# A change to a kernel

A Trainium2 kernel in raw Bass. Each change is traced through the code before it is run; then its result is given, and at the end why.

## The inputs

From the reference program:

~~~python
kernel_name = 'mk_hybrid_d2_jaxref_r8_174a96'
~~~

The reference program's inputs, by name, type and shape:

~~~text
L0_attn_a_x: float32 [2, 1024, 128]
L0_attn_a_Wq: float32 [1024, 128]
L0_attn_a_Wk: float32 [256, 128]
L0_attn_a_Wv: float32 [256, 128]
L0_attn_a_Wo: float32 [128, 1024]
L0_attn_a_qA: float32 [8, 128]
L0_attn_a_qB: float32 [1024, 8]
L0_attn_a_kA: float32 [8, 128]
L0_attn_a_kB: float32 [256, 8]
L0_attn_a_vA: float32 [8, 128]
L0_attn_a_vB: float32 [256, 8]
L0_attn_a_oA: float32 [8, 1024]
L0_attn_a_oB: float32 [128, 8]
L0_attn_b_Wq: float32 [128, 128]
L0_attn_b_bq: float32 [128]
L0_attn_b_Wk: float32 [128, 128]
L0_attn_b_bk: float32 [128]
L0_attn_b_Wv: float32 [128, 128]
L0_attn_b_bv: float32 [128]
L0_attn_b_Wo: float32 [128, 128]
L0_attn_b_bo: float32 [128]
L0_ffn_gate_query: float32 [16, 128]
L0_ffn_log_temp: float32 []
L0_ffn_w1: float32 [16, 128, 512]
L0_ffn_b1: float32 [16, 512]
L0_ffn_w2: float32 [16, 512, 128]
L0_ffn_b2: float32 [16, 128]
L1_attn_a_Wq: float32 [128, 128]
L1_attn_a_Wk: float32 [128, 128]
L1_attn_a_Wv: float32 [128, 128]
L1_attn_a_Wo: float32 [128, 128]
L1_attn_b_time_decay: float32 [128]
L1_attn_b_time_first: float32 [128]
L1_attn_b_time_mix_k: float32 [1, 1, 128]
L1_attn_b_time_mix_v: float32 [1, 1, 128]
L1_attn_b_time_mix_r: float32 [1, 1, 128]
L1_attn_b_W_key: float32 [128, 128]
L1_attn_b_W_value: float32 [128, 128]
L1_attn_b_W_receptance: float32 [128, 128]
L1_attn_b_W_output: float32 [128, 128]
L1_ffn_ln1_w: float32 [128]
L1_ffn_c_attn_w: float32 [128, 384]
L1_ffn_c_proj_w: float32 [128, 128]
L1_ffn_ln2_w: float32 [128]
L1_ffn_router_w: float32 [128, 8]
L1_ffn_w1: float32 [128, 2048]
L1_ffn_w2: float32 [2048, 128]
~~~

## The kernel

This version passes the check below. Parts that the changes do not touch are left out, as marked.

~~~python
from contextlib import ExitStack, contextmanager
import concourse.bass as bass
from concourse import mybir
import numpy as np
F32 = mybir.dt.float32
U32 = mybir.dt.uint32
BF16 = mybir.dt.bfloat16
F32R = mybir.dt.float32r
ALU = mybir.AluOpType
ACT = mybir.ActivationFunctionType
AX = mybir.AxisListType.X
P = 128
B, T = 2, 1024
NT = T // P
TT = B * NT
N = B * T
HALF = 512
MASKED = -1.0e30
NQ, NKV, HD, RANK = 16, 4, 64, 8
# ... lines 20 to 26 left out
EXP_AND_LN = 6
# ... lines 28 to 39 left out
def phase(S, n_sems):
    sems = S.pool[:n_sems]
    with S.nc.Block() as block:
        yield block, sems
    nums = [s.num for s in sems]
    S.nc.multi_engine_barrier(list(S.nc.engines), sems_to_clear=range(min(nums), max(nums) + 1))
class Chain:
    def __init__(self, eng, sem):
        self.eng, self.sem, self.n = eng, sem, 0
    def mark(self, ins):
        self.n += 1
        ins.then_inc(self.sem, 1)
        return self.n
    def wait(self):
        self.eng.wait_ge(self.sem, self.n)
    def link(self, ins):
        self.mark(ins)
        self.wait()
def layer_norm(S, src, loads=(), casts=()):
    with phase(S, 10) as (block, (dve_done, var_ready, std_ready, xn_ready, tp_ready, tp_read, src_landed, constants_landed, landed,
# ... lines 60 to 62 left out
            def _(sp):
                for n, (to, at) in enumerate(loads):
                    sp.dma_start(to, at).then_inc((src_landed, constants_landed, landed)[min(n, 2)], 16)
                sp.wait_ge(src_landed, 16)
                sp.wait_ge(constants_landed, 16)
                sp.wait_ge(landed, 16 * (len(loads) - 2))
        @block.vector
        def _(dve):
            ch = Chain(dve, dve_done)
            if loads:
                dve.wait_ge(src_landed, 16)
            for t in range(TT):
                ch.mark(dve.bn_stats(S.stats[:, t, :], src[:, t, :]))
            ch.wait()
            for t in range(TT):
                ch.mark(dve.bn_aggr(S.mv[:, t, :], S.stats[:, t, :]))
            ch.wait()
            dve.tensor_scalar(S.rstd[:, 0, :], S.mv[:, :, 1], 1e-5, None, ALU.add).then_inc(var_ready, 1)
            dve.wait_ge(std_ready, 1)
            ch.link(dve.reciprocal(S.rstd[:, 0, :], S.rstd[:, 0, :]))
            for t in range(TT):
                dve.tensor_scalar(S.XN[:, t, :], src[:, t, :], S.mv[:, t, 0:1], S.rstd[:, 0, t:t + 1],
                                  ALU.subtract, ALU.mult).then_inc(xn_ready, 1)
            if loads:
                dve.wait_ge(constants_landed, 16)
            for to, at in casts:
                dve.tensor_copy(to, at).then_inc(cast, 1)
        @block.tensor
        def _(pe):
            if loads:
                pe.wait_ge(constants_landed, 16)
            for g in range(TT // 4):
                pe.wait_ge(xn_ready, 4 * g + 4)
                if g >= 2:
                    pe.wait_ge(tp_read, g - 1)
                for k in range(4):
                    t = pe.transpose(S.PS[:, g % 2, k * P:(k + 1) * P], S.XN[:, 4 * g + k, :], S.ident[:])
                t.then_inc(tp_ready, 1)
        @block.scalar
        def _(act):
            act.wait_ge(var_ready, 1)
            act.activation(S.rstd[:, 0, :], S.rstd[:, 0, :], ACT.Sqrt).then_inc(std_ready, 1)
            for g in range(TT // 4):
                act.wait_ge(tp_ready, g + 1)
                act.activation(S.XTf[:, g * HALF:(g + 1) * HALF], S.PS[:, g % 2, :], ACT.Copy).then_inc(tp_read, 1)
class Unit:
    def __init__(self, chains, dst, bias=None, add_scale=None, rows=P, func=None, scale=None,
                 row_bias=None):
        self.chains, self.dst, self.bias, self.add_scale, self.rows = chains, dst, bias, add_scale, rows
        self.func, self.scale, self.row_bias = func, scale, row_bias
def products(S, units):
    on_dve = [u.add_scale is not None or u.row_bias is not None or (n % 2 == 0 and u.func is None) for n, u in enumerate(units)]
    before = [sum(on_dve[:n + 1]) for n in range(len(units))]
    def used(u):
        return max(sl.stop for sl, _ in u.chains)
    with phase(S, 3) as (block, (bank_ready, dve_read, act_read)):
        @block.tensor
        def _(pe):
            for n, u in enumerate(units):
                if n >= 4:
                    if on_dve[n - 4]:
                        pe.wait_ge(dve_read, before[n - 4])
                    else:
                        pe.wait_ge(act_read, n - 3 - before[n - 4])
                for sl, chain in u.chains:
                    for i, (lhsT, rhs) in enumerate(chain):
                        m = pe.matmul(S.PS[0:u.rows, n % 4, sl], lhsT, rhs, start=i == 0, stop=i == len(chain) - 1)
                m.then_inc(bank_ready, 1)
        @block.vector
        def _(dve):
            for n, u in enumerate(units):
                if not on_dve[n]:
                    continue
                dve.wait_ge(bank_ready, n + 1)
                bank = S.PS[0:u.rows, n % 4, 0:used(u)]
                if u.add_scale is not None:
                    dve.scalar_tensor_tensor(u.dst, bank, u.add_scale, u.dst, ALU.mult, ALU.add).then_inc(dve_read, 1)
                elif u.row_bias is not None:
                    dve.tensor_tensor(u.dst.rearrange("p (t c) -> p t c", c=P), bank.rearrange("p (t c) -> p t c", c=P),
                                      u.row_bias.unsqueeze(1).to_broadcast([P, HALF // P, P]), ALU.add).then_inc(dve_read, 1)
                elif u.scale is not None:
                    dve.tensor_scalar(u.dst, bank, u.scale, None, ALU.mult).then_inc(dve_read, 1)
                elif u.bias is not None:
                    dve.tensor_scalar(u.dst, bank, u.bias, None, ALU.add).then_inc(dve_read, 1)
                else:
                    dve.tensor_copy(u.dst, bank).then_inc(dve_read, 1)
        @block.scalar
        def _(act):
            for n, u in enumerate(units):
                if on_dve[n]:
                    continue
                act.wait_ge(bank_ready, n + 1)
                bank = S.PS[0:u.rows, n % 4, 0:used(u)]
                act.activation(u.dst, bank, u.func or (ACT.Identity if u.bias is not None else ACT.Copy),
                               bias=u.bias if u.bias is not None else 0.0,
                               scale=u.scale if u.scale is not None else 1.0).then_inc(act_read, 1)
def channel_units(S, w, dst, src=None, bias=None, func=None, scale=None):
    src = S.XTf if src is None else src
    return [Unit([(slice(0, HALF), [(w, src[:, n * HALF:(n + 1) * HALF])])], dst[:, n * HALF:(n + 1) * HALF],
                 bias=bias, func=func, scale=scale) for n in range(N // HALF)]
def token_units(S, w, dst, src=None, add_scale=None, bias=None):
# ... lines 164 to 170 left out
def passage(S, src, turn=None, pre=(), add=None, post=None, wcol=None, Y=None, to=None, loads=(), split=None):
    G, PS, eps = TT // 4, S.PS, 1e-5
# ... lines 173 to 179 left out
    before = [sum(on_dve[:n + 1]) for n in range(len(units))]
# ... lines 181 to 184 left out
    to = to or (lambda g: S.XTf[:, g * HALF:(g + 1) * HALF])
    def four(x, g):
# ... lines 187 to 191 left out
    with phase(S, 19) as (block, (in_turned, in_copied, pre_ready, pre_read, stats_done, var_ready, std_ready, rstd_ready, y_done,
# ... lines 193 to 196 left out
            def _(sp):
                for dst, at in loads:
                    sp.dma_start(dst, at).then_inc(landed, 16)
                for i in range(3 if split else 0):
                    for n, w in enumerate((T, keys)):
                        sp.wait_ge(part_done, max(part_no[g, n, i] for g in range(2) if (g, n) in widths))
                        for home in homes(S, 0, n, i, keys, True):
                            sp.dma_start(home.rearrange("d h t -> h d t"), parts[:, n, i, 0:w]).then_inc(stored, 16)
                if loads:
                    sp.wait_ge(landed, 16 * len(loads))
                if split:
                    sp.wait_ge(stored, 16 * 9)
        @block.tensor
        def _(pe):
# ... lines 211 to 216 left out
            def first(g):
# ... lines 218 to 259 left out
        def _(act):
# ... lines 261 to 266 left out
            for g in range(G + 3):
# ... lines 268 to 273 left out
                if 0 <= g - 2 < G:
                    act.wait_ge(tp_ready, g - 1)
                    act.activation(to(g - 2), PS[:, g % 2, :], ACT.Copy, scale=1.0 if wcol is None else wcol).then_inc(tp_read, 1)
                if units and 0 <= g - 3 < G:
                    for n in range(per * (g - 3), per * (g - 2)):
                        if not on_dve[n]:
                            u = units[n]
                            act.wait_ge(post_ready, n + 1)
                            act.activation(u.dst, PS[:, 4 + n % 4, :], ACT.Copy,
                                           scale=u.scale if u.scale is not None else 1.0).then_inc(act_read, 1)
                    for k, n, i in part_order if split else ():
                        if (k, i) in (((0, 0),), ((1, 0), (0, 1)), ((0, 2), (1, 1)), ((1, 2),))[g - 3]:
                            if i == 0:
                                u, m = units[per * k + n], per * k + n
                                act.wait_ge(post_ready, m + 1)
                                act.activation(part(k, n, 0), PS[:, 4 + m % 4, 0:widths[k, n]], ACT.Copy,
                                               scale=u.scale if u.scale is not None else 1.0).then_inc(part_done, 1)
# ... lines 291 to 297 left out
        def _(dve):
            ch = Chain(dve, stats_done)
            for g in range(G + 1):
                if g < G:
                    tiles = range(4 * g, 4 * g + 4)
                    if pre:
                        dve.wait_ge(pre_ready, g + 1)
                        dve.scalar_tensor_tensor(four(src, g), PS[:, 2 + g % 2, :], pre[g].add_scale, four(src, g), ALU.mult,
                                                 ALU.add).then_inc(pre_read, 1)
# ... lines 307 to 311 left out
                    ch.wait()
                    for t in tiles:
                        ch.mark(dve.bn_aggr(S.mv[:, t, :], S.stats[:, t, :]))
                    ch.wait()
                    v = S.mv[:, 4 * g:4 * g + 4, 1]
                    if Y is not None:
                        ch.mark(dve.tensor_scalar(S.rstd[:, 1, 4 * g:4 * g + 4], v, 1 + eps, eps * eps, ALU.mult, ALU.add))
                        ch.wait()
                    dve.tensor_scalar(S.rstd[:, 0, 4 * g:4 * g + 4], v, eps, None, ALU.add).then_inc(var_ready, 1)
                if g >= 1:
# ... lines 322 to 325 left out
                    for t in range(4 * g - 4, 4 * g):
                        dve.tensor_scalar(S.XN[:, t, :], src[:, t, :], S.mv[:, t, 0:1], S.rstd[:, 0 if Y is None else 1, t:t + 1],
                                          ALU.subtract, ALU.mult).then_inc(xn_ready, 1)
            for n, u in enumerate(units):
                if split and n % per == per - 1 and n // per >= 2:
                    for k in [x for x in rest_no if x[0] == n // per - 2]:
                        dve.wait_ge(part_done, part_no[k[0], k[1], 1])
                        dve.tensor_tensor(rest(*k), rest(*k), part(*k, 1), ALU.subtract).then_inc(rest_done, 1)
                if on_dve[n]:
                    dve.wait_ge(post_ready, n + 1)
                    bank = PS[:, 4 + n % 4, :]
                    if divmod(n, per) in widths:
                        dve.wait_ge(part_done, part_no[n // per, n % per, 0])
                        dve.scalar_tensor_tensor(rest(*divmod(n, per)), bank[:, 0:widths[divmod(n, per)]],
                                                 u.scale if u.scale is not None else 1.0, part(*divmod(n, per), 0), ALU.mult,
                                                 ALU.subtract).then_inc(dve_read, 1)
                    elif u.row_bias is not None:
                        dve.tensor_tensor(u.dst.rearrange("p (t c) -> p t c", c=P), bank.rearrange("p (t c) -> p t c", c=P),
                                          u.row_bias.unsqueeze(1).to_broadcast([P, HALF // P, P]), ALU.add).then_inc(dve_read, 1)
# ... lines 345 to 347 left out
        def _(pool):
            for g in range(G if Y is not None else 0):
                pool.wait_ge(rstd_ready, g + 1)
                for t in range(4 * g, 4 * g + 4):
                    pool.tensor_scalar(Y[:, t, :], src[:, t, :], S.mv[:, t, 0:1], S.rstd[:, 0, t:t + 1],
                                       ALU.subtract, ALU.mult).then_inc(y_done, 1)
# ... lines 354 to 374 left out
def side_jobs(ng, nu, nk, use_max, lead):
# ... lines 376 to 379 left out
    if use_max:
        first, second = row_jobs(nk)
# ... lines 382 to 411 left out
def four_heads(S, Q, K, V, AO, nk, tri, use_max, SLOTS):
    units, PS, nu, ng = units_of(nk), S.PS, len(units_of(nk)), B * NH // 4
# ... lines 414 to 419 left out
    first, second = row_jobs(nk)
# ... lines 421 to 435 left out
        side, kt, _ = unit
# ... lines 437 to 446 left out
    with phase(S, 26) as (block, sems):
        (cols_ready, exp_done, masked, pv_done, evicted, job_ready, job_read, split_done, c_split, c_copied,
         summed, part_done, rest_done, zeroed, v_ready, ones_set, stored) = sems[:17]
# ... lines 450 to 459 left out
        def _(sp):
# ... lines 461 to 495 left out
            if use_max:
                for i in range(2):
                    sp.dma_start(S.Kst[64 * i + products_of:64 * i + rows_of_stack, :, :].rearrange("p s (n c) -> p (s n) c", c=P),
                                 S.ones_b[0:3, :].unsqueeze(1).to_broadcast([3, 2 * SLOTS * keys // P, P])).then_inc(ones_set, 16)
# ... lines 500 to 518 left out
        def _(pe):
# ... lines 520 to 543 left out
            def values(U):
# ... lines 545 to 548 left out
                if u == 0 and h0 == 0:
                    pe.wait_ge(v_ready, b + 1)
# ... lines 551 to 662 left out
        def _(act):
# ... lines 664 to 668 left out
            for s in range(1, total + LAG + 2):
# ... lines 670 to 672 left out
                for half in range(1 if U < total and narrow(U) else 2):
                    if U < total:
# ... lines 675 to 680 left out
                        if narrow(U):
                            act.activation(S.Pt[:, U % PBUFS, :, c0:HALF].rearrange("p (h a) c -> p a h c", a=2),
                                           PS[:, bank:bank + 2, 0:2 * (HALF - c0)].rearrange("p a (h c) -> p a h c", h=2),
                                           ACT.Exp).then_inc(exp_done, 1)
                            continue
                        act.activation(S.Pt[:, U % PBUFS, 2 * half:2 * half + 2, c0:HALF], PS[:, bank:bank + 2, c0:HALF], ACT.Exp).then_inc(exp_done, 1)
# ... lines 687 to 689 left out
        def _(pool):
# ... lines 691 to 693 left out
            for b in range(B):
                pool.tensor_copy(S.Vx[:, NT * b:NT * (b + 1), :, 0:HD8], V[:, b].rearrange("p t (h e) -> p t h e", e=HD8)).then_inc(v_ready, 1)
            for U in range(total):
                if use_max and U in second_batch:
                    i = second_batch[U]
                    for n in range(2 if i < 2 else 0):
                        pool.wait_ge(part_done, 2 * i + n + 1)
                        x = chunks[n]
                        pool.tensor_tensor(x, x, S.parts[:, n, i, 0:part_width[n]], ALU.subtract).then_inc(rest_done, 1)
# ... lines 703 to 709 left out
        def _(dve):
            own = Chain(dve, split_done)
# ... lines 712 to 726 left out
            for s, events in enumerate(steps):
# ... lines 728 to 730 left out
                if not use_max and s - 1 in second_batch:
                    i = second_batch[s - 1]
                    for n in range(2):
# ... lines 734 to 737 left out
                        if i < 2:
                            dve.wait_ge(part_done, 2 * i + n + 1)
                            dve.tensor_tensor(chunks[n], chunks[n], part, ALU.subtract).then_inc(rest_done, 1)
                for e in events:
# ... lines 742 to 772 left out
                    else:
# ... lines 774 to 777 left out
                        inv = S.rinv[:, out % 2]
                        dve.reciprocal(inv, bank[:, :, :, HD8]).then_inc(summed, 1)
                        dve.wait_ge(summed, out + 1)
                        t0 = NT * b + 4 * side
# ... lines 782 to 786 left out
        outer, S.ctx = S.ctx, ctx
        SLOTS = 4 if len(units_of(nk)) < 4 else 3
        S.Qst, S.Kst = S.sb("q_stack", [P, 2 * SLOTS, T], BF16), S.sb("k_stack", [P, 2 * SLOTS, P * nk(NT - 1)], BF16)
        S.Vx, S.parts = S.sb("v_ones", [P, TT, NH, 32]), S.sb("parts", [P, 2, 3, T], BF16)
        S.Pt, S.Oc, S.rinv = S.sb("probs", [P, PBUFS, 4, HALF]), S.sb("o_sum", [P, 2, HALF]), S.sb("sum_inv", [P, 2, 4, 4])
        S.nmax, S.cs, S.ct = S.sb("neg_max4", [P, 2, 4, 12]), S.sb("c_split4", [P, 2, 96], BF16), S.sb("c_turned4", [P, 2, P], BF16)
        AO = K.rearrange("p (t c) -> p t c", c=P)
        four_heads(S, Q, K, V.rearrange("p (b t c) -> p b t c", b=B, c=P), AO, nk, tri, use_max, SLOTS)
        S.ctx = outer
# ... lines 796 to 819 left out
def wide_heads(S, D, R):
    PS, total, x = S.PS, WINDOWS * STEPS, split_b(S.XTf)
# ... lines 822 to 858 left out
    with phase(S, 18) as (block, (rows_ready, max_done, exp_done, inv_done, pool_normed, act_normed, turned, act_copied,
# ... lines 860 to 864 left out
        def _(sp):
            for g in range(1, NKV):
                last = max(number[job] for job in order if job[0] in ("rope", "value") and job[1] == 2 * g - 1)
                sp.wait_ge(job_ready, last + 1)
                sp.dma_start(R.W[:], D["l0a_w"][g]).then_inc(w_loaded, 16)
                sp.dma_start(R.lb[:], D["l0a_lb"][g]).then_inc(w_loaded, 16)
                sp.wait_ge(job_ready, number["out", 2 * g - 1, 1] + 1)
                sp.dma_start(R.wo[:], D["l0a_wo"][g]).then_inc(o_loaded, 16)
                sp.dma_start(R.oa[:], D["l0a_oa"][g]).then_inc(o_loaded, 16)
# ... lines 874 to 952 left out
        def _(act):
# ... lines 954 to 958 left out
            for s in range(-1, total + NT + LATE + 2):
# ... lines 960 to 976 left out
                if 0 <= r < total and on_act(r):
                    act.wait_ge(inv_done, r + 1)
                    act.activation(R.Pr[:, r % RING, :], R.Pr[:, r % RING, :], ACT.Copy,
                                   scale=R.rinv4[:, r % 4:r % 4 + 1]).then_inc(act_normed, 1)
# ... lines 981 to 983 left out
        def _(dve):
            def turn_part(job, blocks):
                u = unit_no[job[1:]]
                for i in blocks:
                    src, to = slice(32 * i, 32 * i + 32), slice(32 * (i ^ 1), 32 * (i ^ 1) + 32)
                    ins = dve.scalar_tensor_tensor(R.t_sin[to, u % 3, :], PS[src, bank_of(job), :], scale_of(job),
                                                   R.sinT[src, job[2] % 2 * HALF:(job[2] % 2 + 1) * HALF], ALU.mult, ALU.mult)
                return ins
            def read(job):
                bank = bank_of(job)
                dve.wait_ge(job_ready, number[job] + 1)
                if job[0] == "lora":
# ... lines 996 to 999 left out
                    ins = dve.scalar_tensor_tensor(dst, PS[:, bank, 0:(448, 256)[part]], LORA_SCALE, dst, ALU.mult, ALU.add)
# ... lines 1001 to 1010 left out
                else:
                    _, w, part = job
                    t0 = NT * (w % B) + 4 * part
                    dst = S.X[:, t0:t0 + 4, :].rearrange("p t c -> p (t c)")
                    ins = dve.scalar_tensor_tensor(dst, PS[:, bank, :], 1.0, dst, ALU.mult, ALU.add)
# ... lines 1016 to 1043 left out
        def _(pool):
# ... lines 1045 to 1048 left out
            def low(u):
                pool.wait_ge(hi_done, u + 1)
                for rows, hi, lo in targets(u):
                    for own in (sums, rows_divided, lows):
                        if own.n:
                            own.wait()
# ... lines 1055 to 1080 left out
def attention_l0a(S, D, loads, casts):
    with ExitStack() as ctx:
        outer, S.ctx = S.ctx, ctx
        R = Wide(S)
        layer_norm(S, S.X, casts=casts, loads=loads[:2] + [
            (R.W[:], D["l0a_w"][0]), (R.lb[:], D["l0a_lb"][0]), (R.la[:], D["l0a_la"]), (R.cosT[:], D["rope_cos"]),
            (R.sinT[:], D["rope_sin"]), (R.wo[:], D["l0a_wo"][0]), (R.oa[:], D["l0a_oa"][0]), (R.ob[:], D["l0a_ob"])] + loads[2:])
        wide_heads(S, D, R)
        S.ctx = outer
def moe_l0(S, D, post, keys=None):
    with ExitStack() as ctx:
        outer, S.ctx = S.ctx, ctx
        tA, dA = S.sb("snk_t", [P, NT, B * E0]), S.sb("snk_d", [P, NT, B * E0])
        R = B * E0
# ... lines 1095 to 1115 left out
        PS = S.PS
        with phase(S, 13) as (block, (lg, dve_done, to_act, from_act, tp, bc, spread, landed, i_ready, i_copied, marked,
# ... lines 1118 to 1122 left out
            def _(sp):
                for q in range(4):
                    es = slice(4 * q, 4 * q + 4)
                    sp.dma_start(W1a[:, es, :] if q < 3 else W1b[:], D["l0f_w1"][q].rearrange("e p f -> p e f")).then_inc(landed, 16)
                    sp.dma_start(W2[:, es, :, :].rearrange("p e f c -> p (e f) c"),
                                 D["l0f_w2"][q].rearrange("e (f p) c -> p (e f) c", p=P)).then_inc(landed, 16)
                    for e in range(4 * q, 4 * q + 4):
                        sp.dma_start(b1[B * CAP * (e % 2):B * CAP * (e % 2 + 1), e // 2, :],
                                     D["l0f_b1"][e:e + 1, :].to_broadcast([B * CAP, DFF0])).then_inc(landed, 16)
                    for i in range(4):
                        sp.dma_start(b2[CAP * i:CAP * (i + 1), q, :],
                                     D["l0f_b2"][q, i:i + 1, :].to_broadcast([CAP, P])).then_inc(landed, 16)
                sp.wait_ge(landed, 16 * 10 * 4)
            @block.tensor
            def _(pe):
# ... lines 1138 to 1142 left out
                for it in range(SINK - 1):
# ... lines 1144 to 1146 left out
                    pe.matmul(psv, maxB[:].to_broadcast([R, P]), S.ident[0:R, 0:R], start=True, stop=True).then_inc(tp, 1)
# ... lines 1148 to 1168 left out
            def _(act):
                a = Chain(act, from_act)
                act.add_instruction(mybir.InstLoadActFuncSet(name=S.nc.get_next_instruction_name(), act_func_set_id=EXP_AND_LN,
                                                             engine=mybir.EngineType.Activation))
# ... lines 1173 to 1204 left out
            def _(dve):
# ... lines 1206 to 1218 left out
                for it in range(SINK):
                    ch.link(dve.tensor_reduce(mA[:], t3, AX, ALU.max))
                    dve.tensor_tensor(d3, t3, wide(mA), ALU.subtract).then_inc(to_act, 1)
# ... lines 1222 to 1233 left out
                    if it < SINK - 1:
# ... lines 1235 to 1237 left out
                        dve.tensor_tensor(dA[:], tA[:], tall(colmax[:]), ALU.subtract).then_inc(to_act, 1)
# ... lines 1239 to 1244 left out
                        dve.tensor_tensor(colw[:], colmax[:], psv, ALU.subtract).then_inc(to_act, 1)
                        k += 1
                        ch.wait()
# ... lines 1248 to 1253 left out
                    else:
                        dve.tensor_tensor(t3, t3, wide(mA), ALU.subtract).then_inc(bc, 1)
                        dve.wait_ge(tp, 3 * it + 1)
                for r in range(CAP // 8):
# ... lines 1258 to 1267 left out
                    if r < CAP // 8 - 1:
                        ch.link(ins)
                        ch.link(dve.match_replace(aB, v8, left, -3.0e38))
# ... lines 1271 to 1273 left out
                def spread_out(i, v, b):
                    es = slice(E0 * b, E0 * (b + 1))
                    dve.tensor_tensor(dg[:, i, es, :], v[:].unsqueeze(1).to_broadcast([R, E0, CAP]),
                                      S.ident[0:R, es].unsqueeze(2).to_broadcast([R, E0, CAP]), ALU.mult).then_inc(spread, 1)
# ... lines 1278 to 1289 left out
                for i, col in enumerate((idxc, gc)):
                    for s in range(NS):
# ... lines 1292 to 1294 left out
                        ch.link(dve.tensor_tensor_reduce(diag[:, i, :], row, S.ident[:], 1.0, 0.0, ALU.mult, ALU.add, col[:, s:s + 1]))
        PAIRS = E0 // 2
        with phase(S, 6) as (block, (up_ready, up_read, turned, gelu_done, eo_ready, eo_read)):
# ... lines 1298 to 1338 left out
            def _(act):
                for p in range(PAIRS):
                    act.wait_ge(turned, p + 1)
                    if p >= 4:
                        act.wait_ge(eo_ready, (p - 4) // 2 + 1)
                    act.activation(H[:, p % 4, :, :].rearrange("p f s -> p (f s)"), PS[:, 2 + p % 2, :],
                                   ACT.Gelu_apprx_tanh).then_inc(gelu_done, 1)
            @block.gpsimd
            def _(pool):
                for s in range(NS - POOL_SLOTS, NS):
                    pool.tensor_scalar(OHT[:, s, :], S.iota[:], idxc[:, s:s + 1], gc[:, s:s + 1],
                                       ALU.is_equal, ALU.mult)
            @block.vector
            def _(dve):
                def add_bias(q):
                    dve.wait_ge(eo_ready, q + 1)
                    dve.tensor_tensor(EO[:, :, q, :], PS[:, 4 + q % 2, 0:B * P].rearrange("p (b c) -> p b c", b=B),
                                      b2[:, q, :].unsqueeze(1).to_broadcast([P, B, P]), ALU.add).then_inc(eo_read, 1)
                for p in range(PAIRS):
                    dve.wait_ge(up_ready, p + 1)
                    if p >= 2:
                        dve.wait_ge(turned, p - 1)
                    dve.tensor_tensor(Hs[:, p % 2, :], PS[:, p % 2, :], b1[:, p, :], ALU.add).then_inc(up_read, 1)
                    if p < NS - POOL_SLOTS:
                        dve.tensor_scalar(OHT[:, p, :], S.iota[:], idxc[:, p:p + 1], gc[:, p:p + 1],
                                          ALU.is_equal, ALU.mult)
                    if p >= 4 and p % 2 == 0:
                        add_bias(p // 2 - 2)
                for q in range(PAIRS // 2 - 2, PAIRS // 2):
                    add_bias(q)
        units = []
        for b in range(B):
            for t4 in range(NT // 4):
# ... lines 1372 to 1374 left out
                t0 = b * NT + 4 * t4
                units.append(Unit(chains, S.X[:, t0:t0 + 4, :].rearrange("p t c -> p (t c)"), add_scale=1.0))
        parts = W2.rearrange("p e f c -> p (e f c)").bitcast(BF16)[:, 0:2 * 3 * T].rearrange("p (n i t) -> p n i t", n=2, i=3)
        passage(S, S.X, pre=units, post=post, split=keys and (parts, keys))
        S.ctx = outer
def attention_l0b(S, D):
    with ExitStack() as ctx:
        outer, S.ctx = S.ctx, ctx
        Q, K, V = S.qkv
        w, bias = S.w["L0_attn_b"], S.b_rows
        QKt = S.QKV[:, 0:2 * N].rearrange("p (i t c) -> p i t c", i=2, c=P)
        moe_l0(S, D, by_group(token_units(S, w["q"], QKt[:, 0], bias=bias[:, 0, :]), token_units(S, w["k"], QKt[:, 1], bias=bias[:, 1, :]),
                              token_units(S, w["v"], V.rearrange("p (t c) -> p t c", c=P), bias=bias[:, 2, :])))
        with ExitStack() as S.ctx:
            sq = S.sb("l0b_sq", [P, 4, NT, P])
            norm, half_bo = S.sb("l0b_norm", [P, 4, NT, NH]), S.sb("l0b_half_bo", [P, P])
            parts = S.sb("l0b_parts", [P, 2, 3, T], BF16)
            chunks = [(QKt[:, i, NT * b:NT * (b + 1), :], (Q, K)[i][:, b * T:(b + 1) * T]) for b in range(B) for i in range(2)]
            part_order = [(0, 0), (1, 0), (0, 1), (0, 2), (1, 1), (1, 2)]
            part_no = {x: k + 1 for k, x in enumerate(part_order)}
            with phase(S, 13) as (block, (squared, summed, rooted, inverse, done, divided, turned, copied, halved, part_done,
                                          q_rest, k_rest, stored)):
                @block.sync
                def _(sp):
                    for n, i in part_order:
                        sp.wait_ge(part_done, part_no[n, i])
                        for home in homes(S, 0, n, i, T, False):
                            sp.dma_start(home.rearrange("d h t -> h d t"), parts[:, n, i, :]).then_inc(stored, 16)
                    sp.wait_ge(stored, 16 * 11)
                @block.scalar
                def _(act):
                    for c, (x, out) in enumerate(chunks):
                        act.activation(sq[:, c], x, ACT.Square).then_inc(squared, 1)
                    for c in range(4):
                        act.wait_ge(summed, c + 1)
                        act.activation(norm[:, c], norm[:, c], ACT.Sqrt).then_inc(rooted, 1)
                    for c, (x, out) in enumerate(chunks):
                        act.wait_ge(turned, c + 1)
                        banks = S.PS[:, 2 * (c % 2):2 * (c % 2) + 2, :].rearrange("p a c -> p (a c)")
                        act.activation(out, banks, ACT.Copy).then_inc(copied, 1)
                        for n, i in (((0, 0),), ((1, 0), (0, 1)), ((0, 2), (1, 1)), ((1, 2),))[c]:
                            if i == 0:
                                act.wait_ge(copied, n + 1)
                            else:
                                act.wait_ge((q_rest, k_rest)[n], i)
                            act.activation(parts[:, n, i, :], chunks[n][1], ACT.Copy).then_inc(part_done, 1)
                @block.vector
                def _(dve):
                    ch = Chain(dve, done)
                    def total(c):
                        dve.wait_ge(squared, c + 1)
                        dve.tensor_reduce(norm[:, c], sq[:, c].rearrange("p t (h e) -> p t h e", e=HD8), AX,
                                          ALU.add).then_inc(summed, 1)
                    total(0)
                    for c, (x, out) in enumerate(chunks):
# ... lines 1430 to 1435 left out
                        dve.scalar_tensor_tensor(heads, heads, L0B_SCALE if c % 2 == 0 else 1.0,
                                                 norm[:, c].unsqueeze(3).to_broadcast([P, NT, NH, HD8]), ALU.mult,
                                                 ALU.mult).then_inc(divided, 1)
                    for i in range(2):
                        dve.wait_ge(part_done, part_no[1, i])
                        keys = chunks[1][1]
                        dve.tensor_tensor(keys, keys, parts[:, 1, i, :], ALU.subtract).then_inc(k_rest, 1)
                @block.tensor
                def _(pe):
                    for c, (x, out) in enumerate(chunks):
                        pe.wait_ge(divided, c + 1)
                        if c >= 2:
                            pe.wait_ge(copied, c - 1)
                        for t in range(NT):
                            m = pe.transpose(S.PS[:, 2 * (c % 2) + t // 4, t % 4 * P:(t % 4 + 1) * P], x[:, t, :], S.ident[:])
                        m.then_inc(turned, 1)
                @block.gpsimd
                def _(pool):
                    pool.tensor_scalar(half_bo[:], bias[:, 3, :], 0.5, None, ALU.mult).then_inc(halved, 1)
                    pool.wait_ge(halved, 1)
                    pool.tensor_tensor(S.X[:], S.X[:], half_bo[:].unsqueeze(1).to_broadcast([P, TT, P]), ALU.add)
                    for i in range(2):
                        pool.wait_ge(part_done, part_no[0, i])
                        queries = chunks[0][1]
                        pool.tensor_tensor(queries, queries, parts[:, 0, i, :], ALU.subtract).then_inc(q_rest, 1)
        S.ctx = ctx
        turn = narrow_attention(S, Q, K, V, lambda j: j + 1, "diag", False)
        passage(S, S.X, turn=turn, pre=token_units(S, w["o"], S.X, src=turn[1], add_scale=0.5))
        S.ctx = outer
def channel_qkv(S, q, k, v):
    Q, K, V = S.qkv
    return by_group(channel_units(S, q, Q, scale=HD8 ** -0.5), channel_units(S, k, K),
# ... lines 1468 to 1473 left out
def enter_l1(S, turn, pre):
    w = S.w["c_attn"]
    with ExitStack() as ctx:
        outer, S.ctx = S.ctx, ctx
        parts = S.sb("first_parts", [P, 2, 3, T], BF16)
        passage(S, S.X, turn=turn, pre=pre, Y=S.Y, wcol=S.ln1[:], post=channel_qkv(S, *(w[:, i * P:(i + 1) * P] for i in range(3))),
                split=(parts, T))
        S.ctx = outer
def block_l1(S, D):
    with ExitStack() as ctx:
        outer, S.ctx = S.ctx, ctx
# ... lines 1485 to 1489 left out
        passage(S, S.Y, turn=turn, pre=token_units(S, S.w["c_proj"], S.Y, src=turn[1], add_scale=1.0), wcol=S.ln2[:], loads=loads)
        moe_l1(S, W1, W2, S.Y)
        S.ctx = outer
def moe_l1(S, W1, W2, Y):
# ... lines 1494 to 1496 left out
    gate, g2 = S.sb("rt_g", [P, TT, E1]), S.sb("rt_g2", [P, TT, E1])
    H, PAIRS = S.sb("l1f_h", [P, 2, 4, N]), E1 // 2
    PS = S.PS
    psr = PS[:, 7, 0:TT * E1].rearrange("p (t e) -> p t e", e=E1)
    with phase(S, 8) as (block, (routed, shifted, exped, done, h_ready, gelu_done, y_ready, y_read)):
# ... lines 1502 to 1533 left out
        def _(act):
            for p in range(PAIRS):
                for u in range(16):
                    f, n = divmod(u, 4)
                    if p == 1 and u == 4:
                        act.wait_ge(shifted, 1)
                        act.activation(ex[:], lo[:], ACT.Exp).then_inc(exped, 1)
                    act.wait_ge(h_ready, 16 * p + u + 1)
                    if p >= 2 and u == 0:
                        act.wait_ge(y_ready, 8 * (p - 1))
                    act.activation(H[:, p % 2, f, n * HALF:(n + 1) * HALF], PS[:, u % 4, :], ACT.Gelu).then_inc(gelu_done, 1)
        @block.vector
        def _(dve):
            ch = Chain(dve, done)
            def wide(x):
                return x.to_broadcast([P, TT, E1])
            dve.wait_ge(routed, 1)
            ch.link(dve.tensor_reduce(mx[:], psr, AX, ALU.max))
            dve.tensor_tensor(lo[:], psr, wide(mx[:].unsqueeze(2)), ALU.subtract).then_inc(shifted, 1)
            dve.wait_ge(exped, 1)
            ch.link(dve.tensor_reduce(sm[:], ex[:], AX, ALU.add))
            ch.link(dve.reciprocal(sm[:], sm[:]))
            ch.link(dve.tensor_tensor(ex[:], ex[:], wide(sm[:].unsqueeze(2)), ALU.mult))
            for t in range(TT):
                ch.mark(dve.max(t8[:, t, :], ex[:, t, :]))
            ch.wait()
            for t in range(TT):
                ch.mark(dve.max_index(i8[:, t, :], t8[:, t, :], ex[:, t, :]))
            ch.wait()
            ch.link(dve.tensor_copy(if8[:], i8[:]))
            ch.link(dve.tensor_tensor(sm[:].unsqueeze(2), t8[:, :, 0:1], t8[:, :, 1:2], ALU.add))
            ch.link(dve.reciprocal(sm[:], sm[:]))
            ch.link(dve.tensor_tensor(t8[:, :, 0:2], t8[:, :, 0:2], sm[:].unsqueeze(2).to_broadcast([P, TT, 2]), ALU.mult))
            iota8 = S.iota[:, 0:E1].unsqueeze(1).to_broadcast([P, TT, E1])
            for i, g in enumerate((gate, g2)):
                ch.link(dve.tensor_tensor(g[:], wide(if8[:, :, i:i + 1]), iota8, ALU.is_equal))
                ch.link(dve.tensor_tensor(g[:], g[:], wide(t8[:, :, i:i + 1]), ALU.mult))
            ch.link(dve.tensor_tensor(gate[:], gate[:], g2[:], ALU.add))
            for u in range(8 * PAIRS):
                p, e, g = u // 8, u % 8 // 4, u % 4
                dve.wait_ge(y_ready, u + 1)
                if u >= 4:
                    dve.wait_ge(y_read, 4 * (u - 3))
                for k in range(4):
                    t = 4 * g + k
                    dve.scalar_tensor_tensor(Y[:, t, :], PS[:, 4 + u % 4, k * P:(k + 1) * P], gate[:, t, 2 * p + e:2 * p + e + 1],
                                             Y[:, t, :], ALU.mult, ALU.add).then_inc(y_read, 1)
def rwkv(S, D):
    with ExitStack() as ctx:
        outer, S.ctx = S.ctx, ctx
        T1 = T + 1
        Xs = S.sb("rw_x", [P, B, T1])
        O, Pn, Qn = (S.sb(f"rw_{x}", [P, B, T1]) for x in ("o", "pn", "qn"))
        Z, A, Bc, A2, B2 = (S.sb(f"rw_{x}", [P, B, T]) for x in ("z", "a", "bc", "a2", "b2"))
        num, den, inv, gate, out = (S.sb(f"rw_{x}", [P, B, T]) for x in ("num", "den", "inv", "gate", "out"))
        scaled, rest = S.sb("rw_scaled", [P, 3, 2, P]), S.sb("rw_rest", [P, 3])
        decay, neg_decay, neg_first = (S.sb(f"rw_{x}", [P, 1]) for x in ("decay", "neg_decay", "neg_first"))
        weights = [S.w["rwkv"][x] for x in "kvr"]
        passage(S, S.X, add=S.Y, to=lambda g: Xs[:, g // 2, 1 + g % 2 * HALF:1 + (g % 2 + 1) * HALF])
# ... lines 1593 to 1604 stand in the diff
                                          start=j == 0, stop=j == 1)
                    return m
# ... lines 1607 to 1613 stand in the diff
                for b in range(B):
                    pe.wait_ge(z_ready, b + 1)
                    project(2, 0, b).then_inc(r_ready, 1)
            @block.vector
            def _(dve):
                ch = Chain(dve, dve_done)
                ch.link(dve.tensor_scalar(rest[:], S.tmix[:], -1.0, 1.0, ALU.mult, ALU.add))
                for j, share in enumerate((S.tmix, rest)):
                    dve.tensor_scalar(scaled[:, 0, j, :], weights[0], share[:, 0:1], None, ALU.mult).then_inc(k_scaled, 1)
                dve.memset(O[:, :, 0:1], -1e38)
                dve.memset(Pn[:, :, 0:1], 0.0)
                dve.memset(Qn[:, :, 0:1], 0.0)
                dve.memset(Xs[:, :, 0:1], 0.0).then_inc(primed, 1)
# ... lines 1627 to 1658 stand in the diff
                act.wait_ge(dve_done, 1)
                for i in (1, 2):
                    for j, share in enumerate((S.tmix, rest)):
                        act.activation(scaled[:, i, j, :], weights[i], ACT.Copy, scale=share[:, i:i + 1]).then_inc(vr_scaled, 1)
                a.wait()
                act.wait_ge(decayed, 1)
# ... lines 1665 to 1675 stand in the diff
                    act.activation(inv[:, b], inv[:, b], ACT.Exp, scale=-1.0).then_inc(inverse, 1)
                    if b == 0:
                        for c in range(B):
                            act.wait_ge(r_ready, c + 1)
                            act.activation(gate[:, c], banks(0, c), ACT.Sigmoid).then_inc(gated, 1)
        enter_l1(S, None, token_units(S, S.w["rwkv"]["o"], S.X, src=out.rearrange("p b t -> p (b t)"), add_scale=1.0))
        S.ctx = outer
SQUARES = ["l0b_q", "l0b_k", "l0b_v", "l0b_o", "l1a_q", "l1a_k", "l1a_v", "l1a_o", "c_proj",
           "rw_k", "rw_v", "rw_r", "rw_o"]
PACKED = [(n, P) for n in SQUARES + ["ident", "group", "ones"]] + [
    ("before", 2 * P), ("behind", 2 * P), ("c_attn", 3 * P), ("router", E1), ("gq", E0), ("ln1", 1), ("ln2", 1), ("tmix", 3),
    ("tdecay", 1), ("tfirst", 1), ("iota", T), ("tokid", NT)]
def program(nc, D, out):
    with ExitStack() as ctx:
        S = Stage(nc, ctx)
        S.X, S.XN = S.sb("x_res", [P, TT, P]), S.sb("x_norm", [P, TT, P])
        S.XTf = S.sb("x_norm_t", [P, N])
        S.stats, S.mv, S.rstd = S.sb("ln_stats", [P, TT, 6]), S.sb("ln_mv", [P, TT, 2]), S.sb("ln_rstd", [P, 2, TT])
        S.PS = ctx.enter_context(nc.psum_tensor("psum_banks", [P, 8, HALF], F32))
        packed, c0, at = S.sb("packed", [P, sum(w for _, w in PACKED)]), 0, {}
        for name, w in PACKED:
            at[name], c0 = packed[:, c0:c0 + w], c0 + w
        S.ident, S.group, S.ones, S.iota, S.tokid = (at[x] for x in ("ident", "group", "ones", "iota", "tokid"))
        S.ln1, S.ln2, S.tmix, S.tdecay, S.tfirst = (at[x] for x in ("ln1", "ln2", "tmix", "tdecay", "tfirst"))
        S.gq = at["gq"]
        S.ident_b, S.ones_b = (S.sb(x, [P, P], BF16) for x in ("ident_b", "ones_b"))
        S.before, S.behind = (S.sb(x, [P, 2, P], BF16) for x in ("before", "behind"))
        S.w = {"L0_attn_b": {x: at[f"l0b_{x}"] for x in "qkvo"}, "L1_attn_a": {x: at[f"l1a_{x}"] for x in "qkvo"},
               "c_attn": at["c_attn"], "c_proj": at["c_proj"], "router": at["router"],
               "rwkv": {x: at[f"rw_{x}"] for x in "kvro"}}
        S.b_rows = S.sb("b_rows", [P, 4, P])
        S.ltemp = S.sb("ltemp", [P, 1])
        S.q_parts = nc.dram_tensor("q_parts", (B, 3, HD8, NH, T), BF16).ap()
        S.k_eight = nc.dram_tensor("k_eight", (B, 8, HD8, NH, T), BF16).ap()
        by_token = "(t p) c -> p t c"
        attention_l0a(S, D, [(S.X[:], D["x"].rearrange(by_token, p=P)), (packed[:], D["packed"]),
                             (S.b_rows[:], D["b_rows"].to_broadcast([P, 4, P])), (S.ltemp[:], D["ltemp"].to_broadcast([P, 1]))],
                      [(S.ident_b[:], S.ident[:]), (S.ones_b[:], S.ones[:]),
                       (S.before.rearrange("p r q -> p (r q)"), at["before"]), (S.behind.rearrange("p r q -> p (r q)"), at["behind"])])
        S.QKV, S.Y = S.sb("qkv", [P, 3 * N]), S.sb("l1f_y", [P, TT, P])
        S.qkv = [S.QKV[:, i * N:(i + 1) * N] for i in range(3)]
# ... lines 1717 to 1722 left out
        with phase(S, 2) as (block, (added, stored)):
            @block.vector
            def _(dve):
                for g in range(4):
                    four = slice(4 * g, 4 * g + 4)
                    dve.tensor_tensor(S.X[:, four, :], S.X[:, four, :], S.Y[:, four, :], ALU.add).then_inc(added, 1)
            @block.sync
            def _(sp):
                for g in range(4):
                    four = slice(4 * g, 4 * g + 4)
                    sp.wait_ge(added, g + 1)
                    sp.dma_start(out.rearrange(by_token, p=P)[:, four, :], S.X[:, four, :]).then_inc(stored, 16)
                sp.wait_ge(stored, 16 * 4)
def layouts(i):
# ... lines 1737 to 1739 left out
    half = np.concatenate([np.arange(0, HD, 2), np.arange(1, HD, 2)])
    cols = []
    for g in range(NKV):
        q = [(g * REP + h) * HD + half for h in range(REP)]
        cols.append((np.concatenate(q), np.concatenate([g * HD + half] * 2), g * HD + np.arange(HD)))
# ... lines 1745 to 1773 left out
    D["iota"] = np.tile(np.arange(T, dtype=f), (P, 1))
    D["tokid"] = (np.arange(P)[:, None] + P * np.arange(NT)[None, :]).astype(f)
    inv = (f(1) / np.power(f(10000.0), np.arange(0, HD, 2, dtype=f) / f(HD))).astype(f)
    ang = np.arange(T, dtype=f)[:, None] * inv[None, :]
# ... lines 1778 to 1781 left out
def kernel(**inputs):
# ... lines 1783 to 1791 left out
    return r.results[0]["out_x"].reshape(B, T, P)
~~~

## The check

Each version is built for the chip and then run in the instruction-level simulator with its race detector on. The run must end, and the outputs must be finite and agree with the reference within bounds. A version can fail by a data race, a semaphore race, a deadlock, NaN or inf, wrong values, a read of memory that it has not written, or a refusal by the build. The simulator fills memory that was never written with NaN and refuses most reads of bytes that still belong to an earlier tile.

## Change 1, to the kernel above

~~~diff
--- before.py
+++ after.py
@@ -1593,12 +1593,12 @@
         prev, cur = slice(0, T), slice(1, T1)
         def banks(first, b):
             return S.PS[:, first + 2 * b:first + 2 * b + 2, :].rearrange("p a c -> p (a c)")
-        with phase(S, 14) as (block, (dve_done, act_done, primed, decayed, k_scaled, vr_scaled, k_ready, v_ready, r_ready, z_ready,
-                                      exp_out, den_ready, inverse, gated)):
+        with phase(S, 18) as (block, (dve_done, act_done, pool_done, primed, decayed, k_scaled, vr_scaled, k_ready, v_ready, r_ready,
+                                      z_ready, exp_out, sums_ready, values_ready, den_ready, inverse, gated, weighted)):
             @block.tensor
             def _(pe):
-                def project(i, first, b):
-                    for n in range(T // HALF):
+                def project(i, first, b, half=None):
+                    for n in range(T // HALF) if half is None else (half,):
                         for j in range(2):
                             t0 = n * HALF + 1 - j
                             m = pe.matmul(S.PS[:, first + 2 * b + n, :], scaled[:, i, j, :], Xs[:, b, t0:t0 + HALF],
@@ -1607,7 +1607,8 @@
                 pe.wait_ge(primed, 1)
                 pe.wait_ge(k_scaled, 2)
                 for b in range(B):
-                    project(0, 0, b).then_inc(k_ready, 1)
+                    for n in range(T // HALF):
+                        project(0, 0, b, n).then_inc(k_ready, 1)
                 pe.wait_ge(vr_scaled, 4)
                 for b in range(B):
                     project(1, 4, b).then_inc(v_ready, 1)
@@ -1627,32 +1628,56 @@
                 dve.wait_ge(primed, 1)
                 dve.wait_ge(decayed, 1)
                 for b in range(B):
-                    dve.wait_ge(k_ready, b + 1)
-                    ch.link(dve.tensor_tensor_scan(O[:, b, cur], decay[:].to_broadcast([P, T]), banks(0, b), -1e38, ALU.add, ALU.max))
+                    for n in range(T // HALF):
+                        dve.wait_ge(k_ready, 2 * b + n + 1)
+                        t0 = n * HALF
+                        ch.link(dve.tensor_tensor_scan(O[:, b, 1 + t0:1 + t0 + HALF], decay[:].to_broadcast([P, HALF]),
+                                                       S.PS[:, 2 * b + n, :], O[:, b, t0:t0 + 1], ALU.add, ALU.max))
                     dve.tensor_tensor(Z[:, b], banks(0, b), O[:, b, prev], ALU.subtract).then_inc(z_ready, 1)
                 for b in range(B):
                     dve.wait_ge(exp_out, 4 * b + 2)
-                    ch.mark(dve.tensor_tensor_scan(Qn[:, b, cur], A2[:, b], B2[:, b], 0.0, ALU.mult, ALU.add))
+                    dve.tensor_tensor_scan(Qn[:, b, cur], A2[:, b], B2[:, b], 0.0, ALU.mult, ALU.add).then_inc(sums_ready, 1)
+                    dve.wait_ge(sums_ready, b + 1)
                     dve.wait_ge(v_ready, b + 1)
-                    ch.link(dve.tensor_tensor(B2[:, b], B2[:, b], banks(4, b), ALU.mult))
+                    ch.mark(dve.tensor_tensor(B2[:, b], B2[:, b], banks(4, b), ALU.mult))
                     dve.wait_ge(exp_out, 4 * b + 4)
-                    ch.link(dve.tensor_tensor(den[:, b], Qn[:, b, prev], A[:, b], ALU.mult))
-                    dve.tensor_tensor(den[:, b], den[:, b], Bc[:, b], ALU.add).then_inc(den_ready, 1)
-                    ch.mark(dve.tensor_tensor(Z[:, b], Bc[:, b], banks(4, b), ALU.mult))
-                    ch.link(dve.tensor_tensor_scan(Pn[:, b, cur], A2[:, b], B2[:, b], 0.0, ALU.mult, ALU.add))
-                    ch.link(dve.tensor_tensor(num[:, b], Pn[:, b, prev], A[:, b], ALU.mult))
-                    ch.mark(dve.tensor_tensor(num[:, b], num[:, b], Z[:, b], ALU.add))
+                    dve.tensor_tensor(Z[:, b], Bc[:, b], banks(4, b), ALU.mult).then_inc(values_ready, 1)
+                    ch.wait()
+                    dve.tensor_tensor_scan(Pn[:, b, cur], A2[:, b], B2[:, b], 0.0, ALU.mult, ALU.add).then_inc(values_ready, 1)
+                    if b > 0:
+                        ch.link(dve.tensor_tensor(den[:, b], Qn[:, b, prev], A[:, b], ALU.mult))
+                        dve.tensor_tensor(den[:, b], den[:, b], Bc[:, b], ALU.add).then_inc(den_ready, 1)
+                dve.wait_ge(values_ready, 2 * B)
                 for b in range(B):
+                    dve.wait_ge(den_ready, b + 1)
                     dve.wait_ge(inverse, b + 1)
-                    dve.wait_ge(den_ready, b + 1)
                     ch.link(dve.tensor_tensor(B2[:, b], den[:, b], inv[:, b], ALU.mult))
-                    ch.link(dve.scalar_tensor_tensor(inv[:, b], B2[:, b], 2.0, inv[:, b], ALU.subtract, ALU.mult))
-                    ch.link(dve.scalar_tensor_tensor(num[:, b], num[:, b], -1.0, inv[:, b], ALU.mult, ALU.mult))
-                    dve.wait_ge(gated, b + 1)
-                    dve.tensor_tensor(out[:, b], num[:, b], gate[:, b], ALU.mult)
+                    ch.mark(dve.scalar_tensor_tensor(inv[:, b], B2[:, b], 2.0, inv[:, b], ALU.subtract, ALU.mult))
+                ch.wait()
+                for b in range(B):
+                    dve.wait_ge(weighted, b + 1)
+                    dve.scalar_tensor_tensor(out[:, b], num[:, b], -1.0, inv[:, b], ALU.mult, ALU.mult)
+            @block.gpsimd
+            def _(pool):
+                own = Chain(pool, pool_done)
+                pool.wait_ge(sums_ready, 1)
+                pool.wait_ge(exp_out, 4)
+                own.link(pool.tensor_tensor(den[:, 0], Qn[:, 0, prev], A[:, 0], ALU.mult))
+                pool.tensor_tensor(den[:, 0], den[:, 0], Bc[:, 0], ALU.add).then_inc(den_ready, 1)
+                for b in range(B):
+                    pool.wait_ge(values_ready, 2 * b + 2)
+                    pool.wait_ge(exp_out, 4 * b + 4)
+                    own.link(pool.tensor_tensor(num[:, b], Pn[:, b, prev], A[:, b], ALU.mult))
+                    own.mark(pool.tensor_tensor(num[:, b], num[:, b], Z[:, b], ALU.add))
+                own.wait()
+                for b in range(B):
+                    pool.wait_ge(gated, b + 1)
+                    pool.tensor_tensor(num[:, b], num[:, b], gate[:, b], ALU.mult).then_inc(weighted, 1)
             @block.scalar
             def _(act):
                 a = Chain(act, act_done)
+                act.add_instruction(mybir.InstLoadActFuncSet(name=S.nc.get_next_instruction_name(), act_func_set_id=EXP_AND_LN,
+                                                             engine=mybir.EngineType.Activation))
                 a.link(act.activation(neg_decay[:], S.tdecay[:], ACT.Exp))
                 act.activation(decay[:], neg_decay[:], ACT.Copy, scale=-1.0).then_inc(decayed, 1)
                 a.mark(act.activation(neg_first[:], S.tfirst[:], ACT.Copy, scale=-1.0))
@@ -1665,11 +1690,12 @@
                 for b in range(B):
                     act.wait_ge(z_ready, b + 1)
                     four = (A2, 1.0, neg_decay[:]), (B2, -1.0, decay[:]), (A, 1.0, S.tfirst[:]), (Bc, -1.0, neg_first[:])
-                    for x, sign, bias in four:
-                        a.mark(act.activation(x[:, b], Z[:, b], ACT.Relu, bias=bias, scale=sign))
-                    a.wait()
-                    for x, _, _ in four:
-                        act.activation(x[:, b], x[:, b], ACT.Exp, scale=-1.0).then_inc(exp_out, 1)
+                    for two in (four[0:2], four[2:4]):
+                        for x, sign, bias in two:
+                            a.mark(act.activation(x[:, b], Z[:, b], ACT.Relu, bias=bias, scale=sign))
+                        a.wait()
+                        for x, _, _ in two:
+                            act.activation(x[:, b], x[:, b], ACT.Exp, scale=-1.0).then_inc(exp_out, 1)
                 for b in range(B):
                     act.wait_ge(den_ready, b + 1)
                     a.link(act.activation(inv[:, b], den[:, b], ACT.Ln))
~~~

### Trace

1. Hunks in order.
 - The semaphore list grows from 14 to 18, adding `pool_done`, `sums_ready`, `values_ready` and `weighted`.
 - `project` takes a half, and `k_ready` now counts 4 instead of 2.
 - The vector scan over `O` is split into halves of 512 over banks `2 * b + n`.
 - `Qn` now signals `sums_ready`. The `Z` product and the `Pn` scan signal `values_ready`.
 - `den` for b=1 stays on vector, while `den` for b=0 moves to gpsimd. Both signal `den_ready`.
 - `num` moves to gpsimd and the gate product signals `weighted`.
 - Scalar gains an explicit table load, and its Relu/Exp work is split into pairs.

2. Do the names match the count? `dve_done` to `r_ready` make 10 and `z_ready` to `weighted` make 8, which is 18. `four_heads` takes 26 from the same pool, so the slice is long enough.

3. Projection of k. For b=0, n=0 the PE writes bank 0 with j=0 and 1 and increments `k_ready` to 1; n=1 writes bank 1 and gives 2. For b=1, banks 2 and 3 give 3 and 4. Vector waits `2 * b + n + 1`: 1, 2, 3, 4. Can vector read a bank while PE writes it? While vector reads bank 0, PE writes bank 1 or later, and the `Z` subtract over banks 0 and 1 follows the wait for 2. The later r projection into banks 0 to 3 waits `z_ready` at b + 1. PE is the only incrementer of `k_ready`. No bank collision here.

4. Split scan. Half 0 of b=0 writes O columns 1 to 512 with initial operand `O[:, 0, 0:1]`, which the memset set to -1e38, the old immediate. Half 1 writes columns 513 to 1024 with initial `O[:, 0, 512:513]`, the last column of half 0. The Trainium skill warns that a same-engine read after write needs a wait. `ch.link` supplies it, and `dve.wait_ge(primed, 1)` covers the memset. Values carry over exactly.

5. Scalar pairs. For b=0: Relu into A2 and B2, `a.wait()`, two Exps bring `exp_out` to 2; then A and Bc bring it to 4. b=1 brings 6 and 8. Vector's `4 * b + 2` protects A2 and B2, and `4 * b + 4` protects A and Bc. Is Z overwritten under a Relu? `Z[:, b] = Bc * banks` follows `exp_out` at 4b + 4, after all four Relus on b. Only scalar increments `exp_out`. Closed.

6. Vector middle loop, b=0. The `Qn` scan reads B2 and increments `sums_ready` to 1; vector waits 1 before B2 is multiplied in place. That product is marked, Z increments `values_ready` to 1, `ch.wait()` covers B2, and `Pn` increments it to 2. b=1 gives 3 and 4. The last loop overwrites B2, but `dve.wait_ge(values_ready, 2 * B)` waits for both scans. All these increments are vector's own, in queue order, so gpsimd's 2 and 4 are unambiguous.

7. Gpsimd operands. It reads `Qn[:, 0, prev]`, including column 0 from the memset. Vector waited `primed` before the scan that raises `sums_ready`, so the memset precedes. All of Qn, A, Bc, den, Pn, Z, num and gate are SBUF tiles; no PSUM operand reaches gpsimd, as the Trainium skill's PSUM page requires. The in-place den add follows `own.link`. `own.wait()` stands between num's add and the gate product. Legal.

8. `den_ready` is the remaining new count. It has two sources:
 `pool.tensor_tensor(den[:, 0], den[:, 0], Bc[:, 0], ALU.add).then_inc(den_ready, 1)`
 `dve.tensor_tensor(den[:, b], den[:, b], Bc[:, b], ALU.add).then_inc(den_ready, 1)` under `if b > 0`.
 Scalar does `act.wait_ge(den_ready, b + 1)` and then reads `den[:, b]` with Ln. For b=0 it waits for 1. Is value 1 always gpsimd's?

9. Trace vector's path to its increment at b=1. It waits `exp_out` 6, `sums_ready` 2 (own), `v_ready` 2 (PE), `exp_out` 8 (scalar) and its own chain. Scalar reaches `exp_out` 8 through `z_ready` 2 and its own chain; PE reaches `v_ready` 2 through `vr_scaled`. None of these waits on any semaphore gpsimd raises (`pool_done`, `den_ready`, `weighted`). Gpsimd's path is `sums_ready` 1, `exp_out` 4, two tensor ops. So gpsimd's increment for b=0 and vector's for b=1 are unordered.

10. Does another wait rescue it? Scalar's earlier instruction order ends with the Exps at `exp_out` 8, with no gpsimd wait. If vector's increment lands first, `den_ready` is 1 with den[:, 0] perhaps unfinished, and scalar's Ln for b=0 reads it early. Vector's own `dve.wait_ge(den_ready, b + 1)` at b=0 has the same ambiguity, since its own increment can meet it; `inverse` behind it comes from the same scalar wait and adds nothing. The wait for 2 is sound, as it needs both.

11. Which order is likely in time? Gpsimd can start at `exp_out` 4 and does two operations of 1024 elements, roughly 2.2 µs each by scaling the skill's figure. Vector's b=1 increment follows four more Relus and four Exps of about a microsecond each. So gpsimd probably lands first in the run, and values likely come out right; the missing order remains visible to a detector.

12. Tail. `inv` is marked and `ch.wait()` precedes the out product; `weighted` 1 and 2 come from gpsimd alone. Scalar's `gated` rises inside the b == 0 trip after `inverse` 1, so gpsimd's `gated` wait needs only `den_ready` 1 and PE. Gpsimd issued its den work before these, so no cycle forms. The table load adds no shared operand.

13. Weighing: steps 2 to 7 and 12 show sound waits. Steps 8 to 10 show waits for 1 on a semaphore raised by two engines with no order between them. That is structural, present on every schedule; the early read of den[:, 0] is only a possible consequence on some. The forecast is a semaphore race on `den_ready`.

Verdict before the run: it fails with a semaphore race (chance of passing: 10 in 100).

### Result

The version failed with a semaphore race.

~~~text
SemaphoreRace: DVE (I-22958) increments semaphore 114:stage_sem14 from 1 to 2 and is not ordered after Activation (I-23034)'s wait for it >= 1, which can be met by Pool (I-22981) (incremented it to 1) and also by this update: on hardware the wait may pass after either.
~~~

## Trying a fix

Steps 8 to 10 found it. Pool (I-22981) supplies count 1 of `den_ready`, DVE (I-22958) count 2, and Activation (I-23034) waits for 1. The vector increment under `if b > 0` must come after Pool's; waiting there for count `b` supplies that without another semaphore.

~~~diff
--- before.py
+++ after.py
@@ -1647,4 +1647,5 @@
                     if b > 0:
                         ch.link(dve.tensor_tensor(den[:, b], Qn[:, b, prev], A[:, b], ALU.mult))
+                        dve.wait_ge(den_ready, b)
                         dve.tensor_tensor(den[:, b], den[:, b], Bc[:, b], ALU.add).then_inc(den_ready, 1)
                 dve.wait_ge(values_ready, 2 * B)
~~~

Before vector's own increment only Pool can raise `den_ready` to 1, so the added wait orders count 2 after the increment that Activation's wait for 1 counted. The same order serves vector's later wait. Pool's den work needs only `sums_ready` 1 and `exp_out` 4, both reached without this wait, so no cycle forms. The other new counts have one incrementing engine each. The remaining risk is a fault that the early stop hid, such as the explicit table load. Chance of passing: 90 in 100.

The patched version passed the check.

The pass confirms that the wait closes the race and hides no second fault that the check sees; the patched version was not run on a chip. It cures the fault, since Pool's increment is now the only one that can meet a wait for 1. It gives up one overlap: vector's `den` add at b=1 can no longer run ahead of Pool's `den[:, 0]` add, which shares no bytes with it. The printed code shows no other shared count to mend.

## Why change 1 failed

The race detector's message rests on this rule: an increment that a wait did not count, but that could also meet it, must be ordered after that wait, or after the increments that it counted. Before the change vector alone raised `den_ready`, in b order, and that protected the reads of `den[:, 0]`.

A run on a chip could go wrong. The Trainium skill's overview says that engines run in parallel and synchronize only through semaphores, so scalar's `ACT.Ln` could read `den[:, 0]` before gpsimd's add had finished (not run).

The trace in hindsight. Steps 8 and 9 decided the case, and their two sources and missing order hold. Step 8's word "new" does not fit `den_ready` itself, which the list before the change already names; only its second source is new. In the failing run Pool's increment came first, as step 11 held probable; that step's time figures are only estimates.

Step 10's second ambiguity, vector's own `dve.wait_ge(den_ready, b + 1)` at b=0, is not in the message. The code supports it, and the patched version removes it too, because vector's increment now follows Pool's. The pass also leaves the `k_ready`, `sums_ready` and `values_ready` waits of steps 3 and 6 unflagged. Step 2's pool size rests on the printed phase of 26, not on the left-out allocation.

To carry over. When a change moves one trip of a loop to another engine but keeps the shared counting semaphore, check for each wait below the final count whether the other engine's increment could meet it first.
